# A change to a kernel

A Trainium2 kernel in raw Bass. Each change is traced through the code before it is run; then its result is given, and at the end why.

## The inputs

The reference program's inputs, by name, type and shape:

~~~text
x: float32 [50000, 96]
src: int32 [25000]
dst: int32 [25000]
edge_attr_4: float32 [25000, 4]
edge_attr_96: float32 [25000, 96]
L0_gnn_W_edge: float32 [96, 96]
L0_gnn_b_edge: float32 [96]
L0_gnn_eps: float32 []
L0_gnn_W1: float32 [96, 96]
L0_gnn_b1: float32 [96]
L0_gnn_W2: float32 [96, 96]
L0_gnn_b2: float32 [96]
L1_gnn_W_node: float32 [96, 96]
L1_gnn_b_node: float32 [96]
L1_gnn_g_node: float32 [96]
L1_gnn_beta_node: float32 [96]
L1_gnn_W_edge: float32 [4, 96]
L1_gnn_b_edge: float32 [96]
L1_gnn_g_edge: float32 [96]
L1_gnn_beta_edge: float32 [96]
L1_gnn_W_msg: float32 [288, 96]
L1_gnn_b_msg: float32 [96]
L1_gnn_g_msg: float32 [96]
L1_gnn_beta_msg: float32 [96]
~~~

## The kernel

This version passes the check below. Parts that the changes do not touch are left out, as marked.

~~~python
from contextlib import ExitStack
import concourse.bass as bass
from concourse import mybir
FP32 = mybir.dt.float32
BF16 = mybir.dt.bfloat16
INT32 = mybir.dt.int32
ALU = mybir.AluOpType
ACT = mybir.ActivationFunctionType
AX = mybir.AxisListType
P = 128
NODES, EDGES, C, CE = 50000, 25000, 96, 4
LN_EPS = BN_EPS = 1e-5
G = 4
W = G * P
NT = -(-NODES // W) * G
NG = NT // G
ET = -(-EDGES // P)
EG = ET // G
TILES = NT + 1
DUMP = NT - 1
EDGES_LAST = EDGES - (ET - 1) * P
EW_LAST = EDGES - (EG - 1) * W
NW_LAST = NODES - (NG - 1) * W
assert ET % G == 0 and G == 4 and DUMP * P >= NODES and NG == 2 * EG
C1 = C + 1
DEGREE, ONES, UROWS = C, C + 1, C + 2
ZN = 72
ZW = TILES * C1 // ZN
START = 4
def done(g):
    return g + 1 + START
def ago(g, n):
    return g + 1 + START - n
def landed(turn):
    return 16 * (turn + 1)
def pairs_landed(g, pair=0):
    return 16 * (g * 2 + pair)
class Step:
    def __init__(self, it, pos, unroll, count=None):
        self.it, self.pos, self.unroll, self.count = it, pos, unroll, count
    def group(self, lag):
        return self.it * self.unroll + (self.pos - lag)
    def slot(self, lag, depth=2):
        return (self.pos - lag) % depth
    def turn(self, lag, depth=2):
        return self.it * (self.unroll // depth) + (self.pos - lag) // depth
    def live(self, lag):
        return self.count is None or 0 <= self.group(lag) < self.count
    def last(self, lag):
        return self.count is not None and self.group(lag) == self.count - 1
    def again(self, lag, n=2):
        return self.count is None or self.group(lag) >= n
def run_steps(eng, count, lag, step, unroll):
    first, last = lag // unroll + 1, count // unroll
    for t in range(first * unroll):
        step(Step(t // unroll, t % unroll, unroll, count))
    with eng.Fori(first, last) as it:
        for pos in range(unroll):
            step(Step(it, pos, unroll))
    for t in range(last * unroll, count + lag):
        step(Step(t // unroll, t % unroll, unroll, count))
def settle_waits(eng, mark):
    eng.sem_inc(mark, 1)
class Phase:
    def __init__(self, nc, name):
        self.nc, self.name, self.stack = nc, name, ExitStack()
        self.counts = []
    def __enter__(self):
        self.stack.__enter__()
        return self
    def __exit__(self, *a):
        return self.stack.__exit__(*a)
    def sb(self, name, shape, dt=FP32):
        return self.stack.enter_context(self.nc.sbuf_tensor(f"{self.name}_{name}", shape, dt))
    def ps(self, name, shape, dt=FP32):
        return self.stack.enter_context(self.nc.psum_tensor(f"{self.name}_ps_{name}", shape, dt))
    def sem(self, name):
        return self.stack.enter_context(self.nc.semaphore(f"{self.name}_{name}"))
    def sems(self, name, n=2):
        return [self.sem(f"{name}{i}") for i in range(n)]
    def count(self, name):
        s = self.sem(name)
        self.counts.append(s)
        return s
    def prime(self, eng):
        for s in self.counts:
            eng.sem_inc(s, START)
class Kept:
    pass
def span(start, n):
    return slice(start, start + n) if isinstance(start, int) else bass.ds(start, n)
def tiles(g, n=G):
    return span(g * G, n)
def per_tile(a):
    return a.rearrange("p (t o) -> p t o", o=1).broadcast_to([P, a.shape[1], C])
def edge_phase_0(nc, d, k):
    with Phase(nc, "e0") as ph:
        xs = ph.sb("xs", [P, 4, G, C])
        eaT = ph.sb("eaT", [C1, 2, W])
        ea4T = ph.sb("ea4T", [CE, 2, W])
        dr = ph.sb("dst_row", [P, 2, W], INT32)
        h = ph.sb("h", [P, 2, G, C])
        msg = ph.sb("msg", [P, 2, G, C1])
        efT = ph.sb("efT", [C, 2, W])
        S = ph.sb("same_dst", [P, 2, G, 2 * P])
        tot = ph.sb("tot", [P, 2, G, C1])
        junk = ph.sb("junk", [P, G, 2 * P], BF16)
        first = ph.sb("first_mask", [P, 2, 2 * P])
        bn = ph.sb("bn", [P, 2, 3 * G, 2, 3])
        mean2 = ph.sb("mean2", [P, 2, 3 * G])
        dif = ph.sb("dif", [P, 2, 3 * G])
        sq = ph.sb("squares", [P, 2, 3 * G])
        dif2 = ph.sb("dif2", [P, 2, 3 * G])
        var4 = ph.sb("var4", [P, 2, 3 * G])
        sd = ph.sb("std", [P, 2, 3 * G])
        rs = ph.sb("rstd", [P, 2, 3 * G])
        nb = ph.sb("nbias", [P, 2, G])
        earlier = ph.sb("earlier", [P, 2, G])
        dup = ph.sb("dup", [P, 2, G])
        shift = ph.sb("shift", [P, 2, G])
        srci = ph.sb("src_i", [P, ET], INT32)
        dsti = ph.sb("dst_i", [P, ET], INT32)
        lo = ph.sb("lo", [P, ET], INT32)
        hi = ph.sb("hi", [P, ET], INT32)
        dump = ph.sb("dump_less_row", [P, ET])
        dumpi = ph.sb("dump_i", [P, G], INT32)
        dumpf = ph.sb("dump_f", [P, G])
        gidx = ph.sb("gather_idx", [P, 4, G], INT32)
        sidx = ph.sb("scatter_idx", [P, 2, G], INT32)
        zero = ph.sb("zero", [P, ZW])
        ps_pre = [ph.ps(f"pre{s}", [P, G, C]) for s in range(2)]
        ps_tot = [ph.ps(f"tot{s}", [P, G, C1]) for s in range(2)]
        ps_ef = [ph.ps(f"ef{s}", [C, W]) for s in range(2)]
        const_in, idx_in = ph.sem("const_in"), ph.sem("idx_in")
        zero_made, agg0_zeroed = ph.sem("zero_made"), ph.sem("agg0_zeroed")
        masks_made, masks_filled = ph.sem("masks_made"), ph.sem("masks_filled")
        rows_made, ones_made = ph.sem("rows_made"), ph.sem("ones_made")
        ea_in, ea4_in, dr_in, x_in = (ph.sems(n) for n in ("ea_in", "ea4_in", "dr_in", "x_in"))
        xs_in, scattered = ph.sems("xs_in", 4), ph.sems("scattered")
        gidx_made = ph.count("gidx_made")
        bn_made, halves_made, dif2_made, var_made = (ph.count(n) for n in ("bn_made", "halves_made", "dif2_made", "var_made"))
        std_made, rs_made, nb_made = ph.count("std_made"), ph.count("rs_made"), ph.count("nb_made")
        h_made, msg_made = ph.count("h_made"), ph.count("msg_made")
        S_made, earlier_made, dup_made = ph.count("S_made"), ph.count("earlier_made"), ph.count("dup_made")
        shift_made, srow_made, sidx_made = ph.count("shift_made"), ph.count("srow_made"), ph.count("sidx_made")
        pre_made, ef_made, tot_made = ph.count("pre_made"), ph.count("ef_made"), ph.count("tot_made")
        efr_made, efst_made, tot_out = ph.count("efr_made"), ph.count("efst_made"), ph.count("tot_out")
        pool_mark, dve_mark = ph.sem("pool_mark"), ph.sem("dve_mark")
        xrows = d["x"].rearrange("p t c -> (p t) c")
        aggrows = d["agg0"].rearrange("p t c -> (p t) c")
        LAG = 6
        def steps(eng, step):
            run_steps(eng, EG, LAG, step, 4)
        with nc.Block() as block:
            @block.sync
            def _(sp):
                sp.dma_start(srci[:, :], d["src_col"]).then_inc(idx_in, 16)
                sp.dma_start(dsti[:, :], d["dst_col"]).then_inc(idx_in, 16)
                for to, of in ((k.w_e0[:, :], d["w_e0"]), (k.w_ef[:, :], d["w_ef"]), (k.b_ef[:, :], d["b_ef"]),
                               (k.one_eps[:, :], d["eps"].broadcast_to([P, 1])),
                               (k.w1[:, :], d["w1"]), (k.b1[:, :], d["b1"]), (k.w2[:, :], d["w2"]),
                               (k.w_node[:, :], d["w_node"]), (k.b_node[:, :], d["b_node"]),
                               (k.w_msg[:, :, :], d["w_msg"].rearrange("a i o -> i a o")),
                               (k.b_msg[C:C1, :], d["b_msg"]), (k.bn_gb[:, :], d["bn_gb"])):
                    sp.dma_start(to, of).then_inc(const_in, 16)
                def step(t):
                    if t.live(0):
                        g, s = t.group(0), t.slot(0)
                        sp.wait_ge(ef_made, ago(g, 2))
                        sp.dma_start(ea4T[:, s, :], d["ea4T"][:, span(g * W, W)]).then_inc(ea4_in[s], 16)
                        sp.wait_ge(bn_made, ago(g, 2))
                        sp.dma_start(k.R[:, span(g * 2 * G, 2 * G), :], d["x"][:, span(g * 2 * G, 2 * G), :]).then_inc(x_in[s], 16)
                    if t.live(2):
                        g, s = t.group(2), t.slot(2)
                        sp.wait_ge(pre_made, ago(g, 2))
                        sp.dma_start(eaT[0:C, s, :], d["eaT"][:, span(g * W, W)]).then_inc(ea_in[s], 16)
                        sp.wait_ge(earlier_made, ago(g, 2))
                        sp.dma_start(dr[:, s, :], d["dst_row"][:, span(g * W, W)].broadcast_to([P, W])).then_inc(dr_in[s], 16)
                for t in range(2):
                    step(Step(0, t, 4, EG))
                sp.wait_ge(zero_made, 1)
                flat = d["agg0"].rearrange("p t c -> p (t c)")
                with sp.Fori(0, ZN) as i:
                    sp.dma_start(flat[:, bass.ds(i * ZW, ZW)], zero[:, :]).then_inc(agg0_zeroed, 16)
                sp.dma_start(flat[:, ZN * ZW:TILES * C1], zero[:, 0:TILES * C1 - ZN * ZW]).then_inc(agg0_zeroed, 16)
                for t in range(2, 4):
                    step(Step(0, t, 4, EG))
                with sp.Fori(1, EG // 4) as it:
                    for pos in range(4):
                        step(Step(it, pos, 4))
                for t in range(EG // 4 * 4, EG + 2):
                    step(Step(t // 4, t % 4, 4, EG))
            @block.gpsimd
            def _(pool):
                ph.prime(pool)
                pool.memset(zero[:, :], 0.0).then_inc(zero_made, 1)
                pool.memset(k.ident[:, :], 0.0).then_inc(masks_filled, 1)
                pool.memset(first[:, :, :], 1.0).then_inc(masks_filled, 1)
                pool.memset(msg[:, :, :, C:C1], 1.0).then_inc(ones_made, 1)
                pool.wait_ge(masks_filled, 2)
                pool.affine_select(out=k.ident[:, :], in_=k.ident[:, :], compare_op=ALU.not_equal, fill=1.0,
                                   base=0, pattern=[[-1, P]], channel_multiplier=1).then_inc(masks_made, 1)
                for u in range(2):
                    pool.affine_select(out=first[:, u, :], in_=first[:, u, :], compare_op=ALU.is_gt, fill=0.0,
                                       base=u * P, pattern=[[-1, 2 * P]], channel_multiplier=1).then_inc(masks_made, 1)
                for u in range(2):
                    pool.iota(dumpi[:, u:G:2], pattern=[[0, G // 2]], base=DUMP + u, channel_multiplier=TILES).then_inc(masks_made, 1)
                def gather(t, j):
                    s = t.slot(0, 4)
                    if j == 0:
                        pool.wait_ge(gidx_made, done(t.group(0)))
                        pool.wait_ge(h_made, ago(t.group(0), 4))
                        settle_waits(pool, pool_mark)
                    pool.indirect_dma_start(out=xs[:, s, j, :], out_offset=None, in_=xrows,
                                            in_offset=bass.IndirectOffsetOnAxis(ap=gidx[:, s, j:j + 1], axis=0)).then_inc(xs_in[s], 16)
                def scatter(t, j):
                    g = t.group(6)
                    if j == 0:
                        pool.wait_ge(tot_out, done(g))
                        pool.wait_ge(sidx_made, done(g))
                        if not t.again(6, 1):
                            pool.wait_ge(agg0_zeroed, 16 * (ZN + 1))
                    if j == 2 or j == 0 and t.again(6, 1):
                        for u in range(2):
                            pool.wait_ge(scattered[u], pairs_landed(g, j // 2))
                        settle_waits(pool, pool_mark)
                    pool.indirect_dma_start(out=aggrows, out_offset=bass.IndirectOffsetOnAxis(ap=sidx[:, t.slot(6), j:j + 1], axis=0),
                                            in_=tot[:, t.slot(6), j, :], in_offset=None, compute_op=ALU.add,
                                            bounds_check=P * TILES - 1, oob_is_err=True).then_inc(scattered[j % 2], 16)
                def step(t):
                    for half in range(2):
                        if t.live(6):
                            for j in (2 * half, 2 * half + 1):
                                scatter(t, j)
                        if t.live(0):
                            for j in (2 * half, 2 * half + 1):
                                gather(t, j)
                steps(pool, step)
                for u in range(2):
                    pool.wait_ge(scattered[u], pairs_landed(EG))
            @block.vector
            def _(dve):
                V = nc.vector
                V.memset(eaT[C:C1, :, :], 1.0).then_inc(ones_made, 1)
                dve.wait_ge(idx_in, 32)
                n = 0
                for of, to in ((srci, k.src_row), (dsti, k.dst_row)):
                    V.tensor_scalar(lo[:, :], of[:, :], P - 1, None, ALU.bitwise_and).then_inc(rows_made, 1)
                    V.tensor_scalar(hi[:, :], of[:, :], 7, None, ALU.logical_shift_right).then_inc(rows_made, 1)
                    dve.wait_ge(rows_made, n + 2)
                    V.scalar_tensor_tensor(to[:, :], lo[:, :], float(TILES), hi[:, :], ALU.mult, ALU.add).then_inc(rows_made, 1)
                    n += 3
                    dve.wait_ge(rows_made, n)
                V.tensor_copy(k.dst_f[:, :], dsti[:, :])
                dve.wait_ge(masks_made, 5)
                V.tensor_copy(dumpf[:, :], dumpi[:, :]).then_inc(rows_made, 1)
                dve.wait_ge(rows_made, n + 1)
                V.tensor_tensor(dump[:, :].rearrange("p (g j) -> p g j", j=G),
                                dumpf[:, :].rearrange("p (o j) -> p o j", o=1).broadcast_to([P, EG, G]),
                                k.dst_row[:, :].rearrange("p (g j) -> p g j", j=G), ALU.subtract).then_inc(rows_made, 1)
                dve.wait_ge(const_in, 16 * 12)
                V.tensor_scalar(k.one_eps[:, :], k.one_eps[:, :], 1.0, None, ALU.add)
                V.memset(k.ln_eps[:, :], LN_EPS).then_inc(rows_made, 1)
                dve.wait_ge(rows_made, n + 3)
                def step(t):
                    if t.live(0):
                        V.tensor_copy(gidx[:, t.slot(0, 4), :], k.src_row[:, tiles(t.group(0))]).then_inc(gidx_made, 1)
                    if t.live(3):
                        g, s = t.group(3), t.slot(3)
                        dve.wait_ge(std_made, done(g))
                        V.reciprocal(rs[:, s, :], sd[:, s, :]).then_inc(rs_made, 1)
                        dve.wait_ge(rs_made, done(g))
                        V.scalar_tensor_tensor(nb[:, s, :], mean2[:, s, 0:G], -0.5, rs[:, s, 0:G], ALU.mult, ALU.mult).then_inc(nb_made, 1)
                        V.tensor_scalar(k.mean[:, span(g * 2 * G, 2 * G)], mean2[:, s, G:3 * G], 0.5, None, ALU.mult)
                        V.tensor_scalar(k.rstd[:, span(g * 2 * G, 2 * G)], rs[:, s, G:3 * G], k.one_eps[:, :], None, ALU.mult)
                        dve.wait_ge(efr_made, done(g))
                        V.bn_stats(k.ef_bn[:, span(g, 1), :], efT[:, s, 0:EW_LAST if t.last(3) else W]).then_inc(efst_made, 1)
                    if t.live(5):
                        g, s = t.group(5), t.slot(5)
                        dve.wait_ge(srow_made, done(g))
                        if t.again(5):
                            for u in range(2):
                                dve.wait_ge(scattered[u], pairs_landed(g - 1))
                        settle_waits(dve, dve_mark)
                        V.tensor_copy(sidx[:, s, :], k.scatter_row[:, tiles(g)]).then_inc(sidx_made, 1)
                    if t.live(2):
                        g, s = t.group(2), t.slot(2)
                        dve.wait_ge(x_in[s], landed(t.turn(2)))
                        dve.wait_ge(xs_in[t.slot(2, 4)], 16 * G * (t.turn(2, 4) + 1))
                        for j in range(G):
                            V.bn_stats(bn[:, s, j, :, :], xs[:, t.slot(2, 4), j, :])
                        for j in range(2 * G):
                            last = V.bn_stats(bn[:, s, G + j, :, :], k.R[:, span(g * 2 * G + j, 1), :])
                        last.then_inc(bn_made, 1)
                    if t.live(4):
                        g, s = t.group(4), t.slot(4)
                        dve.wait_ge(dr_in[s], landed(t.turn(4)))
                        dve.wait_ge(tot_made, ago(g, 2))
                        for j in range(G):
                            pair = dr[:, s, (j // 2) * 2 * P:(j // 2 + 1) * 2 * P]
                            last = V.tensor_scalar(S[:, s, j, :], pair, k.dst_f[:, span(g * G + j, 1)], None, ALU.is_equal)
                        last.then_inc(S_made, 1)
                    if t.live(2):
                        g, s = t.group(2), t.slot(2)
                        dve.wait_ge(bn_made, done(g))
                        V.tensor_tensor(mean2[:, s, :], bn[:, s, :, 0, 1], bn[:, s, :, 1, 1], ALU.add)
                        V.tensor_tensor(dif[:, s, :], bn[:, s, :, 0, 1], bn[:, s, :, 1, 1], ALU.subtract)
                        V.tensor_tensor(sq[:, s, :], bn[:, s, :, 0, 2], bn[:, s, :, 1, 2], ALU.add).then_inc(halves_made, 1)
                        dve.wait_ge(halves_made, done(g))
                        V.tensor_tensor(dif2[:, s, :], dif[:, s, :], dif[:, s, :], ALU.mult).then_inc(dif2_made, 1)
                        dve.wait_ge(dif2_made, done(g))
                        V.scalar_tensor_tensor(var4[:, s, :], sq[:, s, :], 4.0 / C, dif2[:, s, :], ALU.mult, ALU.add).then_inc(var_made, 1)
                    if t.live(4):
                        g, s = t.group(4), t.slot(4)
                        for j in range(G):
                            n = (j % 2 + 1) * P
                            at = (j // 2) * 2 * P
                            last = V.scalar_tensor_tensor(junk[:, j, 0:n], dr[:, s, at:at + n], k.dst_f[:, span(g * G + j, 1)],
                                                          first[:, j % 2, 0:n], ALU.is_equal, ALU.mult, accum_out=earlier[:, s, j:j + 1])
                        last.then_inc(earlier_made, 1)
                        dve.wait_ge(earlier_made, done(g))
                        V.tensor_scalar(dup[:, s, :], earlier[:, s, :], 0.0, None, ALU.is_gt).then_inc(dup_made, 1)
                        dve.wait_ge(dup_made, done(g))
                        V.tensor_tensor(shift[:, s, :], dup[:, s, :], dump[:, tiles(g)], ALU.mult).then_inc(shift_made, 1)
                        dve.wait_ge(shift_made, done(g))
                        V.tensor_tensor(k.scatter_row[:, tiles(g)], shift[:, s, :], k.dst_row[:, tiles(g)], ALU.add).then_inc(srow_made, 1)
                steps(dve, step)
            @block.scalar
            def _(act):
                A = nc.scalar
                act.wait_ge(rows_made, 9)
                def step(t):
                    if t.live(4):
                        g, s = t.group(4), t.slot(4)
                        act.wait_ge(pre_made, done(g))
                        act.wait_ge(tot_made, ago(g, 2))
                        A.activation(msg[:, s, :, 0:C], ps_pre[s][:, :, :], ACT.Relu).then_inc(msg_made, 1)
                    if t.live(3):
                        g, s = t.group(3), t.slot(3)
                        act.wait_ge(nb_made, done(g))
                        act.wait_ge(pre_made, ago(g, 2))
                        for j in range(G):
                            last = A.activation(h[:, s, j, :], xs[:, t.slot(3, 4), j, :], ACT.Relu, bias=nb[:, s, j:j + 1], scale=rs[:, s, j:j + 1])
                        last.then_inc(h_made, 1)
                    if t.live(2):
                        g, s = t.group(2), t.slot(2)
                        act.wait_ge(ef_made, done(g))
                        act.wait_ge(efst_made, ago(g, 2))
                        A.activation(efT[:, s, :], ps_ef[s][:, :], ACT.Relu, bias=k.b_ef[:, :]).then_inc(efr_made, 1)
                        act.wait_ge(var_made, done(g))
                        act.wait_ge(rs_made, ago(g, 2))
                        A.activation(sd[:, s, :], var4[:, s, :], ACT.Sqrt, bias=k.ln_eps[:, :], scale=0.25).then_inc(std_made, 1)
                    if t.live(5):
                        g, s = t.group(5), t.slot(5)
                        act.wait_ge(tot_made, done(g))
                        if t.again(5):
                            for u in range(2):
                                act.wait_ge(scattered[u], pairs_landed(g - 1))
                        A.copy(tot[:, s, :, :], ps_tot[s][:, :, :]).then_inc(tot_out, 1)
                steps(act, step)
            @block.tensor
            def _(pe):
                T = nc.tensor
                pe.wait_ge(const_in, 16 * 12)
                pe.wait_ge(masks_made, 5)
                pe.wait_ge(ones_made, 2)
                def step(t):
                    if t.live(4):
                        g, s = t.group(4), t.slot(4)
                        pe.wait_ge(ea_in[s], landed(t.turn(4)))
                        pe.wait_ge(msg_made, ago(g, 2))
                        pe.wait_ge(h_made, done(g))
                        for j in range(G):
                            T.matmul(ps_pre[s][:, j, :], eaT[:, s, j * P:(j + 1) * P], k.w_e0[:, :], start=True, stop=False)
                            last = T.matmul(ps_pre[s][:, j, :], k.ident[:, :], h[:, s, j, :], start=False, stop=True)
                        last.then_inc(pre_made, 1)
                    if t.live(2):
                        g, s = t.group(2), t.slot(2)
                        pe.wait_ge(ea4_in[s], landed(t.turn(2)))
                        pe.wait_ge(efr_made, ago(g, 2))
                        T.matmul(ps_ef[s][:, :], k.w_ef[:, :], ea4T[:, s, :], start=True, stop=True).then_inc(ef_made, 1)
                    if t.live(5):
                        g, s = t.group(5), t.slot(5)
                        pe.wait_ge(S_made, done(g))
                        pe.wait_ge(msg_made, done(g))
                        pe.wait_ge(tot_out, ago(g, 2))
                        for j in range(G):
                            for u in range(2):
                                i = j // 2 * 2 + u
                                last = T.matmul(ps_tot[s][:, j, :], S[:, s, i, (j % 2) * P:(j % 2 + 1) * P], msg[:, s, i, :],
                                                start=(u == 0), stop=(u == 1))
                        last.then_inc(tot_made, 1)
                steps(pe, step)
def node_phase(nc, d, k):
    with Phase(nc, "n0") as ph:
# ... lines 396 to 404 left out
        h1 = ph.sb("h1", [P, 4, G, C])
        zero = ph.sb("zero", [P, 2 * G, C])
        efmv = ph.sb("ef_mean_var", [C, 2])
        efsd = ph.sb("ef_std", [C, 1])
# ... lines 409 to 424 left out
        LAG = 11
        def steps(eng, step):
            run_steps(eng, NG, LAG, step, 4)
        with nc.Block() as block:
            @block.sync
            def _(sp):
                sp.wait_ge(zero_made, 1)
                sp.dma_start(d["agg1"][:, NT:TILES, :], zero[:, 0:TILES - NT, :]).then_inc(agg1_zeroed, 16)
                sp.dma_start(d["h1"][:, NT:TILES, :], zero[:, 0:TILES - NT, :]).then_inc(agg1_zeroed, 16)
                def step(t):
                    if t.live(11):
                        g, s = t.group(11), t.slot(11, 4)
                        sp.wait_ge(h1_made[t.slot(11)], t.turn(11) + 1)
                        sp.dma_start(d["h1"][:, tiles(g), :], h1[:, s, :, :]).then_inc(h1_out[s], 16)
                    if t.live(0):
                        g, s = t.group(0), t.slot(0, 4)
                        sp.wait_ge(T_made, ago(g, 4))
                        sp.dma_start(agg[:, s, :, :], d["agg0"][:, tiles(g), :]).then_inc(agg_in[s], 16)
                        if t.pos % 2 == 0:
                            sp.dma_start(d["agg1"][:, tiles(g, 2 * G), :], zero[:, :, :]).then_inc(agg1_zeroed, 16)
                    if t.live(5):
                        g, s = t.group(5), t.slot(5)
                        sp.wait_ge(hhT_made, done(g))
                        sp.dma_start(d["uT"][DEGREE:UROWS, span(g * W, W)], hhT[DEGREE:UROWS, s, :]).then_inc(rows_out[s], 16)
# ... lines 449 to 455 left out
            def _(pool):
                ph.prime(pool)
                for out in h1_out + rows_out:
                    pool.sem_inc(out, 16)
                pool.memset(zero[:, :, :], 0.0).then_inc(zero_made, 1)
                def step(t):
                    if t.live(2):
                        g, s = t.group(2), t.slot(2, 4)
                        pool.wait_ge(h0_made, done(g))
                        pool.wait_ge(agg_in[s], landed(t.turn(2, 4)))
                        pool.tensor_tensor(agg[:, s, :, 0:C], h0[:, t.slot(2), :, :], agg[:, s, :, 0:C], ALU.add).then_inc(hh_made, 1)
                    if t.live(0):
                        g, s = t.group(0), t.slot(0)
                        pool.wait_ge(hh_made, ago(g, 2))
                        pool.tensor_tensor(h0[:, s, :, :], k.R[:, tiles(g), :], per_tile(k.mean[:, tiles(g)]), ALU.subtract).then_inc(less_made, 1)
                    if t.live(10) and not t.slot(10):
                        g, s = t.group(10), t.slot(10)
                        pool.wait_ge(relu_made, done(g))
                        pool.wait_ge(rs_made, done(g))
                        pool.tensor_tensor(h1[:, t.slot(10, 4), :, :], h1[:, t.slot(10, 4), :, :], per_tile(rs[:, s, :]), ALU.mult).then_inc(h1_made[s], 1)
                steps(pool, step)
            @block.scalar
            def _(act):
                A = nc.scalar
# ... lines 480 to 482 left out
                def step(t):
                    if t.live(9):
                        g, s = t.group(9), t.slot(9)
                        act.wait_ge(nm_made, done(g))
                        act.wait_ge(rs_made, ago(g, 2))
                        A.activation(sd[:, s, :], mv[:, s, :, 1], ACT.Sqrt, bias=k.ln_eps[:, :]).then_inc(std_made, 1)
                        act.wait_ge(h1_out[t.slot(9, 4)], landed(t.turn(9, 4)))
                        for j in range(G):
                            last = A.activation(h1[:, t.slot(9, 4), j, :], k.R[:, span(g * G + j, 1), :], ACT.Relu, bias=nm[:, s, j:j + 1])
                        last.then_inc(relu_made, 1)
                    if t.live(4):
                        g, s = t.group(4), t.slot(4)
                        act.wait_ge(T_made, done(g))
                        act.wait_ge(w1_made, ago(g, 2))
                        act.wait_ge(rows_out[s], landed(t.turn(4)))
                        A.copy(hhT[0:C1, s, :], ps_T[s][:, :]).then_inc(hhT_made, 1)
                    if t.live(6):
                        g, s = t.group(6), t.slot(6)
                        act.wait_ge(w1_made, done(g))
                        act.wait_ge(w2_made, ago(g, 2))
                        A.activation(r1T[0:C, s, :], ps_1[s][:, :], ACT.Relu, bias=k.b1[:, :]).then_inc(r1_made, 1)
                steps(act, step)
            @block.vector
            def _(dve):
                V = nc.vector
# ... lines 508 to 522 left out
                def step(t):
                    if t.live(8):
                        g, s = t.group(8), t.slot(8)
                        dve.wait_ge(w2_made, done(g))
                        V.tensor_tensor(k.R[:, tiles(g), :], ps_2[s][:, :, :], k.R[:, tiles(g), :], ALU.add).then_inc(x1_made, 1)
                    if t.live(1):
                        g, s = t.group(1), t.slot(1)
                        dve.wait_ge(less_made, done(g))
                        V.scalar_tensor_tensor(h0[:, s, :, :], h0[:, s, :, :], 0.0, per_tile(k.rstd[:, tiles(g)]), ALU.max, ALU.mult).then_inc(h0_made, 1)
                    if t.live(8):
                        g, s = t.group(8), t.slot(8)
                        dve.wait_ge(x1_made, done(g))
                        settle_waits(dve, dve_mark)
                        for j in range(G):
                            last = V.bn_stats(bn[:, s, j, :], k.R[:, span(g * G + j, 1), :])
                        last.then_inc(bn_made, 1)
                    if t.live(10):
                        g, s = t.group(10), t.slot(10)
                        dve.wait_ge(std_made, done(g))
                        if t.again(10):
                            dve.wait_ge(h1_made[s], t.turn(10))
                        V.reciprocal(rs[:, s, :], sd[:, s, :]).then_inc(rs_made, 1)
                    if t.live(8):
                        g, s = t.group(8), t.slot(8)
                        dve.wait_ge(bn_made, done(g))
                        dve.wait_ge(relu_made, ago(g, 2))
                        settle_waits(dve, dve_mark)
                        for j in range(G):
                            last = V.bn_aggr(mv[:, s, j, :], bn[:, s, j, :])
                        last.then_inc(mv_made, 1)
                    if t.live(10) and t.slot(10):
                        g, s = t.group(10), t.slot(10)
                        dve.wait_ge(relu_made, done(g))
                        dve.wait_ge(rs_made, done(g))
                        V.tensor_tensor(h1[:, t.slot(10, 4), :, :], h1[:, t.slot(10, 4), :, :], per_tile(rs[:, s, :]), ALU.mult).then_inc(h1_made[s], 1)
                    if t.live(8):
                        g, s = t.group(8), t.slot(8)
                        dve.wait_ge(mv_made, done(g))
                        V.tensor_scalar(nm[:, s, :], mv[:, s, :, 0], -1.0, None, ALU.mult).then_inc(nm_made, 1)
                steps(dve, step)
            @block.tensor
            def _(pe):
                T = nc.tensor
# ... lines 566 to 568 left out
                def step(t):
                    if t.live(7):
                        g, s = t.group(7), t.slot(7)
                        pe.wait_ge(r1_made, done(g))
                        pe.wait_ge(x1_made, ago(g, 2))
                        for j in range(G):
                            last = T.matmul(ps_2[s][:, j, :], r1T[:, s, j * P:(j + 1) * P], k.w2[:, :], start=True, stop=True)
                        last.then_inc(w2_made, 1)
                    if t.live(3):
                        g, s = t.group(3), t.slot(3)
                        pe.wait_ge(hh_made, done(g))
                        pe.wait_ge(hhT_made, ago(g, 2))
                        for j in range(G):
                            last = T.transpose(ps_T[s][:, j * P:(j + 1) * P], agg[:, t.slot(3, 4), j, :], k.ident[:, :])
                        last.then_inc(T_made, 1)
                    if t.live(5):
                        g, s = t.group(5), t.slot(5)
                        pe.wait_ge(hhT_made, done(g))
                        pe.wait_ge(r1_made, ago(g, 2))
                        T.matmul(ps_1[s][:, :], k.w1[:, :], hhT[0:C, s, :], start=True, stop=True).then_inc(w1_made, 1)
                steps(pe, step)
def edge_phase_1(nc, d, k):
    with Phase(nc, "e1") as ph:
# ... lines 592 to 599 left out
        S = ph.sb("same_dst", [P, 2, G, 2 * P])
# ... lines 601 to 627 left out
        LAG = 4
        def steps(eng, step):
            run_steps(eng, EG, LAG, step, 4)
        with nc.Block() as block:
            @block.sync
            def _(sp):
                def step(t):
                    if t.live(2):
                        for v in range(2):
                            u = t.group(2) * 2 + v
                            sp.wait_ge(uT_made, done(u))
                            sp.dma_start(d["uT"][0:C, span(u * W, W)], uT[:, v, :]).then_inc(uT_out[v], 16)
                    if t.live(0):
                        g, s = t.group(0), t.slot(0)
                        for v in range(2):
                            u = g * 2 + v
                            sp.wait_ge(hT_made, ago(u, 2))
                            sp.dma_start(h1[:, v, :, :], d["h1"][:, tiles(u), :]).then_inc(h1_in[v], 16)
                        sp.wait_ge(ef_made, ago(g, 2))
                        sp.dma_start(ea4T[:, s, :], d["ea4T"][:, span(g * W, W)]).then_inc(ea4_in[s], 16)
                        sp.wait_ge(S_made, ago(g, 2))
                        sp.dma_start(dr[:, s, :], d["dst_row"][:, span(g * W, W)].broadcast_to([P, W])).then_inc(dr_in[s], 16)
                steps(sp, step)
                for v in range(2):
                    sp.wait_ge(uT_out[v], landed(EG))
            @block.gpsimd
            def _(pool):
# ... lines 655 to 659 left out
                def gather(t, j):
                    g, s = t.group(0), t.slot(0, 4)
                    if j == 0:
                        pool.wait_ge(gidx_made, done(g))
                        pool.wait_ge(s_made, ago(g, 4))
                        pool.wait_ge(d_made, ago(g, 4))
                        settle_waits(pool, pool_mark)
                    for v, (to, got) in enumerate(((hs, hs_in), (hd, hd_in))):
                        pool.indirect_dma_start(out=to[:, s, j, :], out_offset=None, in_=hrows,
                                                in_offset=bass.IndirectOffsetOnAxis(ap=gidx[:, s, v, j:j + 1], axis=0)).then_inc(got[s], 16)
                def scatter(t, j):
                    g = t.group(4)
                    if j == 0:
                        pool.wait_ge(tot_out, done(g))
                        pool.wait_ge(sidx_made, done(g))
                    if j == 2 or j == 0 and t.again(4, 1):
                        for u in range(2):
                            pool.wait_ge(scattered[u], pairs_landed(g, j // 2))
                        settle_waits(pool, pool_mark)
                    pool.indirect_dma_start(out=aggrows, out_offset=bass.IndirectOffsetOnAxis(ap=sidx[:, t.slot(4), j:j + 1], axis=0),
                                            in_=tot[:, t.slot(4), j, :], in_offset=None, compute_op=ALU.add,
                                            bounds_check=P * TILES - 1, oob_is_err=True).then_inc(scattered[j % 2], 16)
                def step(t):
                    for half in range(2):
                        if t.live(0):
                            for j in (2 * half, 2 * half + 1):
                                gather(t, j)
                        if t.live(4):
                            for j in (2 * half, 2 * half + 1):
                                scatter(t, j)
                steps(pool, step)
                for u in range(2):
                    pool.wait_ge(scattered[u], pairs_landed(EG))
            @block.vector
            def _(dve):
                V = nc.vector
                V.memset(efT[C:C1, :], 1.0).then_inc(ones_made, 1)
                def indices(t):
                    g, s = t.group(0), t.slot(0, 4)
                    if t.again(0, 4):
                        dve.wait_ge(hs_in[s], 16 * G * t.turn(0, 4))
                        dve.wait_ge(hd_in[s], 16 * G * t.turn(0, 4))
                        settle_waits(dve, dve_mark)
                    V.tensor_copy(gidx[:, s, 0, :], k.src_row[:, tiles(g)])
                    V.tensor_copy(gidx[:, s, 1, :], k.dst_row[:, tiles(g)]).then_inc(gidx_made, 1)
                def step(t):
                    if t.live(0):
                        indices(t)
                    if t.live(2):
                        g, s = t.group(2), t.slot(2)
                        dve.wait_ge(d_made, done(g))
                        dve.wait_ge(m_made, ago(g, 1))
                        V.tensor_copy(hdT[:, :], ps_d[:, :]).then_inc(dT_out, 1)
                    if t.live(1):
                        for v in range(2):
                            u = t.group(1) * 2 + v
                            dve.wait_ge(hT_made, done(u))
                            dve.wait_ge(u_made, ago(u, 2))
                            V.tensor_copy(h1T[:, v, :], ps_hT[:, :]).then_inc(hT_out, 1)
                    if t.live(2):
                        dve.wait_ge(dr_in[s], landed(t.turn(2)))
                        dve.wait_ge(tot_made, ago(g, 2))
                        for j in range(G):
                            pair = dr[:, s, (j // 2) * 2 * P:(j // 2 + 1) * 2 * P]
                            last = V.tensor_scalar(S[:, s, j, :], pair, k.dst_f[:, span(g * G + j, 1)], None, ALU.is_equal)
                        last.then_inc(S_made, 1)
                    if t.live(3):
                        g, s = t.group(3), t.slot(3)
                        if t.again(3):
                            for u in range(2):
                                dve.wait_ge(scattered[u], pairs_landed(g - 1))
                        settle_waits(dve, dve_mark)
                        V.tensor_copy(sidx[:, s, :], k.scatter_row[:, tiles(g)]).then_inc(sidx_made, 1)
                    if t.live(1):
                        for v in range(2):
                            u = t.group(1) * 2 + v
                            dve.wait_ge(uT_made, done(u))
                            settle_waits(dve, dve_mark)
                            V.bn_stats(k.u_bn[:, span(u, 1), :], uT[:, v, 0:NW_LAST if v and t.last(1) else W]).then_inc(ubn_made, 1)
# ... lines 739 to 742 left out
            def _(act):
                A = nc.scalar
                def step(t):
                    if t.live(3):
                        g, s = t.group(3), t.slot(3)
                        act.wait_ge(m_made, done(g))
                        act.wait_ge(tot_made, ago(g, 2))
                        A.activation(msg[:, s, :, 0:C], ps_m[:, :, :], ACT.Relu).then_inc(msg_made, 1)
                    if t.live(2):
                        g = t.group(2)
                        act.wait_ge(s_made, done(g))
                        act.wait_ge(m_made, ago(g, 1))
                        A.copy(hsT[:, :], ps_s[:, :]).then_inc(sT_out, 1)
                        act.wait_ge(ef_made, done(g))
                        A.activation(efT[0:C, :], ps_ef[:, :], ACT.Relu, bias=k.b_ef[:, :]).then_inc(ef_out, 1)
                    if t.live(3):
                        g, s = t.group(3), t.slot(3)
                        act.wait_ge(tot_made, done(g))
                        if t.again(3):
                            for w in range(2):
                                act.wait_ge(scattered[w], pairs_landed(g - 1))
                        A.copy(tot[:, s, :, :], ps_tot[:, :, :]).then_inc(tot_out, 1)
                    if t.live(1):
                        for v in range(2):
                            u = t.group(1) * 2 + v
                            act.wait_ge(u_made, done(u))
                            act.wait_ge(ubn_made, ago(u, 2))
                            act.wait_ge(uT_out[v], landed(t.group(1)))
                            A.activation(uT[:, v, :], ps_u[:, :], ACT.Relu, bias=k.b_node[:, :]).then_inc(uT_made, 1)
                steps(act, step)
            @block.tensor
            def _(pe):
                T = nc.tensor
# ... lines 776 to 778 left out
                def transposes(to, of, s, made):
                    for j in range(G):
                        last = T.transpose(to[:, j * P:(j + 1) * P], of[:, s, j, :], k.ident[:, :])
                    last.then_inc(made, 1)
                def node_T(t, v):
                    u = t.group(1) * 2 + v
                    pe.wait_ge(h1_in[v], landed(t.group(1)))
                    pe.wait_ge(hT_out, ago(u, 1))
                    transposes(ps_hT, h1, v, hT_made)
                def node_mm(t, v):
                    u = t.group(1) * 2 + v
                    pe.wait_ge(hT_out, done(u))
                    pe.wait_ge(uT_made, ago(u, 1))
                    T.matmul(ps_u[:, :], k.w_node[:, :], h1T[:, v, :], start=True, stop=True).then_inc(u_made, 1)
                def step(t):
                    if t.live(3):
                        g, s = t.group(3), t.slot(3)
                        pe.wait_ge(sT_out, done(g))
                        pe.wait_ge(dT_out, done(g))
                        pe.wait_ge(ef_out, done(g))
                        pe.wait_ge(msg_made, ago(g, 1))
                        for j in range(G):
                            for n, (x, w) in enumerate(((hsT, k.w_msg[:, 0, :]), (hdT, k.w_msg[:, 1, :]), (efT, k.w_ef_msg[:, :]))):
                                last = T.matmul(ps_m[:, j, :], x[:, j * P:(j + 1) * P], w, start=(n == 0), stop=(n == 2))
                        last.then_inc(m_made, 1)
                    if t.live(2):
                        g, s = t.group(2), t.slot(2, 4)
                        pe.wait_ge(hs_in[s], 16 * G * (t.turn(2, 4) + 1))
                        pe.wait_ge(sT_out, ago(g, 1))
                        transposes(ps_s, hs, s, s_made)
                        pe.wait_ge(hd_in[s], 16 * G * (t.turn(2, 4) + 1))
                        pe.wait_ge(dT_out, ago(g, 1))
                        transposes(ps_d, hd, s, d_made)
                        pe.wait_ge(ea4_in[t.slot(2)], landed(t.turn(2)))
                        pe.wait_ge(ef_out, ago(g, 1))
                        T.matmul(ps_ef[:, :], k.w_ef[:, :], ea4T[:, t.slot(2), :], start=True, stop=True).then_inc(ef_made, 1)
                    if t.live(1):
                        node_T(t, 0)
                    if t.live(3):
                        g, s = t.group(3), t.slot(3)
                        pe.wait_ge(msg_made, done(g))
                        for j in range(G):
                            r = EDGES_LAST if j == G - 1 and t.last(3) else P
                            last = T.matmul(ps_gram[:, :], msg[0:r, s, j, 0:C], msg[0:r, s, j, :], start=False, stop=(r < P))
                        if t.last(3):
                            last.then_inc(gram_made, 1)
                        pe.wait_ge(S_made, done(g))
                        pe.wait_ge(tot_out, ago(g, 1))
                        for j in range(G):
                            for u in range(2):
                                i = j // 2 * 2 + u
                                last = T.matmul(ps_tot[:, j, :], S[:, s, i, (j % 2) * P:(j % 2 + 1) * P], msg[:, s, i, 0:C],
                                                start=(u == 0), stop=(u == 1))
                        last.then_inc(tot_made, 1)
                    if t.live(1):
                        node_T(t, 1)
                        for v in range(2):
                            node_mm(t, v)
                steps(pe, step)
def final_phase(nc, d, k):
    with Phase(nc, "f") as ph:
# ... lines 840 to 858 left out
        SETUP = 9
        LAG = 5
        def steps(eng, step):
            run_steps(eng, NG, LAG, step, 4)
        with nc.Block() as block:
            @block.sync
            def _(sp):
                def step(t):
                    if t.live(0):
                        g, s = t.group(0), t.slot(0, 4)
                        sp.wait_ge(y_made, ago(g, 4))
                        sp.dma_start(agg[:, s, :, :], d["agg1"][:, tiles(g), :]).then_inc(agg_in[s], 16)
                        sp.wait_ge(ps_made, ago(g, 4))
                        sp.dma_start(uT[:, s, :], d["uT"][:, span(g * W, W)]).then_inc(uT_in[s], 16)
                steps(sp, step)
            @block.gpsimd
            def _(pool):
                ph.prime(pool)
                for out in y_out:
                    pool.sem_inc(out, 16)
                def step(t):
                    if t.live(4):
                        g, s = t.group(4), t.slot(4, 4)
                        pool.wait_ge(sum_made, done(g))
                        pool.wait_ge(scaled, done(g))
                        pool.tensor_tensor(y[:, s, :, :], y[:, s, :, :], agg[:, s, :, :], ALU.add).then_inc(y_made, 1)
                steps(pool, step)
            @block.vector
            def _(dve):
                V = nc.vector
                n = 0
                def settle(ins):
                    nonlocal n
                    n += 1
                    ins.then_inc(setup, 1)
                    dve.wait_ge(setup, n)
# ... lines 895 to 914 left out
                def step(t):
                    if t.live(3):
                        g, s = t.group(3), t.slot(3, 4)
                        dve.wait_ge(ps_made, done(g))
                        dve.wait_ge(y_out[s], landed(t.turn(3, 4)))
                        V.tensor_tensor(y[:, s, :, :], ps_y[t.slot(3)][:, :, :], k.R[:, tiles(g), :], ALU.add).then_inc(sum_made, 1)
                    if t.live(2):
                        g, s = t.group(2), t.slot(2, 4)
                        dve.wait_ge(agg_in[s], landed(t.turn(2, 4)))
                        V.tensor_tensor(agg[:, s, :, :], agg[:, s, :, :], a_rows, ALU.mult).then_inc(scaled, 1)
                steps(dve, step)
            @block.scalar
            def _(act):
                A = nc.scalar
                act.wait_ge(setup, 4)
                A.activation(sd[:, :], st[:, :, 1], ACT.Sqrt, bias=k.ln_eps[0:C, :]).then_inc(std_made, 1)
                def step(t):
                    if t.live(5):
                        g, s = t.group(5), t.slot(5, 4)
                        act.wait_ge(y_made, done(g))
                        act.dma_start(d["out"][:, tiles(g), :], y[:, s, :, :]).then_inc(y_out[s], 16)
                steps(act, step)
                for s in range(4):
                    act.wait_ge(y_out[s], landed(-(-(NG - s) // 4)))
            @block.tensor
            def _(pe):
                T = nc.tensor
# ... lines 942 to 945 left out
                def step(t):
                    if t.live(2):
                        g, s = t.group(2), t.slot(2, 4)
                        pe.wait_ge(uT_in[s], landed(t.turn(2, 4)))
                        pe.wait_ge(sum_made, ago(g, 2))
                        for j in range(G):
                            last = T.matmul(ps_y[t.slot(2)][:, j, :], uT[:, s, j * P:(j + 1) * P], w[:, :], start=True, stop=True)
                        last.then_inc(ps_made, 1)
                steps(pe, step)
def gnn_kernel(nc, d):
    with Phase(nc, "all") as ph:
        k = Kept()
        k.R = ph.sb("x", [P, NT, C])
# ... lines 959 to 978 left out
        k.bn_gb = ph.sb("bn_gb", [C, 6])
        k.ef_bn = ph.sb("ef_bn", [C, EG, 6])
        k.u_bn = ph.sb("u_bn", [C, NG, 6])
        k.gram = ph.sb("gram", [C, C1])
# ... lines 983 to 986 left out
def kernel(x, src, dst, edge_attr_4, edge_attr_96, L0_gnn_W_edge, L0_gnn_b_edge, L0_gnn_eps, L0_gnn_W1, L0_gnn_b1,
           L0_gnn_W2, L0_gnn_b2, L1_gnn_W_node, L1_gnn_b_node, L1_gnn_g_node, L1_gnn_beta_node, L1_gnn_W_edge,
           L1_gnn_b_edge, L1_gnn_g_edge, L1_gnn_beta_edge, L1_gnn_W_msg, L1_gnn_b_msg, L1_gnn_g_msg, L1_gnn_beta_msg):
    import numpy as np
    from concourse import bacc
    from concourse.bass_utils import run_bass_kernel_spmd
    def table(a):
        padded = np.zeros((TILES * P, a.shape[1]), a.dtype)
        padded[:a.shape[0]] = a
        return np.ascontiguousarray(padded.reshape(TILES, P, -1).transpose(1, 0, 2))
    def edges(a, fill):
        padded = np.full(ET * P, fill, np.int32)
        padded[:EDGES] = a
        return padded
    def transposed(a):
        padded = np.zeros((a.shape[1], ET * P), a.dtype)
        padded[:, :EDGES] = np.asarray(a).T
        return padded
    def column(a):
        return np.asarray(a).reshape(-1, 1)
# ... lines 1007 to 1024 left out
    d = {n: nc.dram_tensor(f"in_{n}", a.shape, mybir.dt.from_np(a.dtype), kind="ExternalInput").ap()
         for n, a in arrays.items()}
    d["agg0"] = nc.dram_tensor("agg0", (P, TILES, C1), FP32, kind="Internal").ap()
    d["agg1"] = nc.dram_tensor("agg1", (P, TILES, C), FP32, kind="Internal").ap()
    d["h1"] = nc.dram_tensor("h1", (P, TILES, C), FP32, kind="Internal").ap()
    d["uT"] = nc.dram_tensor("uT", (UROWS, NT * P), FP32, kind="Internal").ap()
    d["out"] = nc.dram_tensor("out", (P, NT, C), FP32, kind="ExternalOutput").ap()
# ... lines 1032 to 1035 left out
~~~

## The check

Each version is built for the chip and then run in the instruction-level simulator with its race detector on. The run must end, and the outputs must be finite and agree with the reference within bounds. A version can fail by a data race, a semaphore race, a deadlock, NaN or inf, wrong values, a read of memory that it has not written, or a refusal by the build. The simulator fills memory that was never written with NaN and refuses most reads of bytes that still belong to an earlier tile.

## Change 1, to the kernel above

~~~diff
--- before.py
+++ after.py
@@ -176,16 +176,16 @@
                         sp.dma_start(eaT[0:C, s, :], d["eaT"][:, span(g * W, W)]).then_inc(ea_in[s], 16)
                         sp.wait_ge(earlier_made, ago(g, 2))
                         sp.dma_start(dr[:, s, :], d["dst_row"][:, span(g * W, W)].broadcast_to([P, W])).then_inc(dr_in[s], 16)
-                for t in range(2):
-                    step(Step(0, t, 4, EG))
+                flat = d["agg0"].rearrange("p t c -> p (t c)")
+                step(Step(0, 0, 4, EG))
+                step(Step(0, 1, 4, EG))
                 sp.wait_ge(zero_made, 1)
-                flat = d["agg0"].rearrange("p t c -> p (t c)")
-                with sp.Fori(0, ZN) as i:
-                    sp.dma_start(flat[:, bass.ds(i * ZW, ZW)], zero[:, :]).then_inc(agg0_zeroed, 16)
+                for t in range(2, 8):
+                    with sp.Fori((t - 2) * ZN // 6, (t - 1) * ZN // 6) as i:
+                        sp.dma_start(flat[:, bass.ds(i * ZW, ZW)], zero[:, :]).then_inc(agg0_zeroed, 16)
+                    step(Step(t // 4, t % 4, 4, EG))
                 sp.dma_start(flat[:, ZN * ZW:TILES * C1], zero[:, 0:TILES * C1 - ZN * ZW]).then_inc(agg0_zeroed, 16)
-                for t in range(2, 4):
-                    step(Step(0, t, 4, EG))
-                with sp.Fori(1, EG // 4) as it:
+                with sp.Fori(2, EG // 4) as it:
                     for pos in range(4):
                         step(Step(it, pos, 4))
                 for t in range(EG // 4 * 4, EG + 2):
~~~

### Trace

1. The diff, in order, all on the sync queue of `edge_phase_0`.
 - `flat` is bound earlier; it is only a view of `d["agg0"]`.
 - The loop `for t in range(2)` becomes two explicit calls, `step(Step(0, 0, 4, EG))` and `step(Step(0, 1, 4, EG))`.
 - One `Fori(0, ZN)` of zeroing DMAs becomes six `Fori` pieces, each followed by one step, for t = 2..7. Touched: `agg0`, `zero`, `agg0_zeroed`.
 - The tail zeroing DMA now follows step 7 instead of preceding step 2.
 - The steady `Fori` begins at 2 instead of 1.

2. Constants. NODES = 50000 and W = 512, so ceil(50000/512) = 98, NT = 392, NG = 98. ET = ceil(25000/128) = 196, EG = 49, TILES = 393, C1 = 97. TILES*C1 = 38121; ZW = 38121 // 72 = 529; 72*529 = 38088; the tail is 33 columns.

3. Piece bounds: (t-2)*72//6 gives 0, 12, 24, 36, 48, 60 and the ends 12 through 72. Precedence is left to right, so (t-2)*72 is divided by 6, exact each time. The pieces cover 0..71 once each. The tail covers 38088..38121. Total increments are 73 of 16, and the scatter waits for `16 * (ZN + 1)` = 1168. The count agrees.

4. Steps issued: 0, 1, then 2..7, then `Fori(2, 12)` with EG // 4 = 12, giving 8..47, then `range(48, 51)`. Each step from 0 to 50 appears once. Steps 4..7 were formerly `Step(it, pos, 4)` without count; now `Step(1, 0..3, 4, 49)`. For t = 4: group(0) = 1*4+0 = 4, slot(0) = 0, group(2) = 2, slot(2) = (0-2)%2 = 0. `live(0)` and `live(2)` hold for 4..7. The same DMAs result with integer indices; `span` takes an int as a plain slice.

5. Could the sync queue now block before the tail zeroing while something it needs waits on that zeroing? Step t waits, at lag 0, on `ef_made >= ago(t,2)` and `bn_made >= ago(t,2)`; at lag 2, on `pre_made >= ago(t-2,2)` and `earlier_made >= ago(t-2,2)`. Values include START = 4, so group g-2 must be done when g >= 2. For step 7: `ef_made` of group 5, `bn_made` of group 5, `pre_made` of group 3, `earlier_made` of group 3.
 The zeroing gates only `scatter(t, 0)` for group 0, at pool step 6, where `if not t.again(6, 1)` holds. In pool step 6, scatter(0,0) precedes gather of group 6. So before zeroing completes, the pool can issue gathers 0..5 only.

6. Does anything needed by sync step 7 depend on gather 6 or on a scatter?
 - `bn_made` of group 5 is produced in dve step 7 (lag 2) and needs `xs_in` of group 5: gather 5 is in pool step 5, before the block. It also needs `x_in` of group 5, issued in sync step 5.
 - dve reaches step 7 only after completing step 6, and in step 7 the blocks ahead of bn are: `gidx` of group 7; lag 3 for group 4; lag 5 for group 2.
 - The lag 5 block of group 2 waits `if t.again(5)`: `again(5)` has n = 2, so `group >= 2` holds at group 2. It then waits `scattered[u] >= pairs_landed(1)` = 16*2 = 32, i.e. the scatters of group 0 landed.
 So `bn_made` of group 5 in dve step 7 comes after a wait on group 0's scatters.

7. What does sync step 7 actually need? `ago(7, 2)` = 7+1+4-2 = 10; `done(5)` = 5+1+4 = 10. So `bn_made >= 10` requires group 5's bn, which is dve step 7. In that step the order in the code is: lag 0, lag 3, lag 5, lag 2. The lag 5 block sits before the lag 2 block, and the vector queue runs in order. Group 2's `dve.wait_ge(scattered[u], pairs_landed(g - 1))` with g = 2 therefore stands before `last.then_inc(bn_made, 1)` of group 5.

8. The scatter side. `scattered[0] >= 32` needs j = 0 and j = 2 of group 0. Scatter j = 0 of group 0 waits `agg0_zeroed >= 1168`. All 73 zeroing DMAs must land. By the time sync reaches step 7, the pieces for t = 2..7 have issued 72 DMAs (the piece for t = 7 precedes step 7), worth 1152. The tail DMA, the 73rd, is issued after step 7. So `agg0_zeroed` stops at 1152.
 Cycle: sync step 7 waits `bn_made >= 10`; vector step 7 waits `scattered >= 32`; the pool waits `agg0_zeroed >= 1168`; the tail DMA waits behind sync step 7.

9. Can an escape exist? Is sync step 7's first wait different: `ef_made >= 10`, group 5, PE step 7? PE step 7 runs lag 4 (group 3) first, which needs `h_made` of group 3, ACT step 6, and `ea_in` of group 3, sync step 5. Whether that passes does not matter, as the `bn_made` wait follows it in the same step. Could `bn_made` be incremented elsewhere? `prime` adds 4, and each dve lag 2 block adds 1: groups 0..4 give 9. The value 10 needs group 5. Nothing else prints an increment of `bn_made`.
 `scattered` is a plain `ph.sems`, not a `count`, so `prime` does not raise it. The scatters are its only source.

10. Does an earlier step hit it? Sync step 6 needs `bn_made` of group 4, produced in dve step 6; its lag 5 block is for group 1, where `again(5)` is false, so no scatter wait. Dve step 6 also needs `efr_made`, `std_made` of group 3 and `dr_in` of group 2 (sync step 4), all free of the scatter. Sync step 6's `earlier_made` is of group 2, dve step 6. It passes. Step 7 is the first stall.

11. The original order for contrast: the tail DMA was issued after step 1, with only `zero_made` ahead, so no such edge existed. Other hazards: the pieces write disjoint columns and read only `zero`, written before `zero_made`. No race comes from these.

12. Weighing: the counts, coverage and step set agree, but the tail zeroing is placed after a step whose `bn_made` wait depends, through vector and pool queues, on that same tail. All edges are printed and each queue takes its waits in order, so the stall holds on every schedule. The forecast is a deadlock at sync step 7.

Verdict before the run: it deadlocks (chance of passing: 3 in 100).

### Result

The version deadlocked.

~~~text
DeadlockException: Deadlock detected!
simulate(): machine quiescent with 5 timeline(s) still parked — deadlock:
  Core 0: SP waits for DVE, DVE waits for PL, PL waits for SP.
  The program has branches, so an instruction said to be still to come may never run.
  Core 0: SP is stuck at I-190 (DMACopy, kernel.py:172): e0_bn_made (Sem123) is 9 and must be >= 10. DVE I-1144 (BNStats, kernel.py:293) would add 1, but comes 14 instructions after I-1129, where DVE is stuck; 7 more instructions would add to it.
  Core 0: DVE is stuck at I-1129 (EventSemaphore, just before kernel.py:285): e0_scattered0 (Sem120) is 0 and must be >= 32. PL I-464 (DMACopy, kernel.py:227) would add 16, but comes 1 instruction after I-463, where PL is stuck; 25 more instructions would add to it.
  Core 0: PL is stuck at I-463 (RegisterMove, just before kernel.py:227): e0_agg0_zeroed (Sem103) is 1152 and must be >= 1168. SP I-195 (DMACopy, kernel.py:187) would add 16, but comes 3 instructions after I-190, where SP is stuck.
  Core 0: PE is stuck at I-2544 (EventSemaphore, just before kernel.py:390): e0_S_made (Sem132) is 7 and must be >= 8. DVE I-1150 (TensorScalarPtr, kernel.py:301) would add 1, but comes 19 instructions after I-1129, where DVE is stuck; 9 more instructions would add to it.
  Core 0: ACT is stuck at I-2200 (EventSemaphore, just before kernel.py:352): e0_var_made (Sem126) is 9 and must be >= 10. DVE I-1158 (TensorScalarPtr, kernel.py:312) would add 1, but comes 24 instructions after I-1129, where DVE is stuck; 7 more instructions would add to it.
~~~

## Trying a fix

Steps 7 and 8 found it: SP's I-190 is step 7's `bn_made` wait (9 of 10), DVE's I-1129 the `scattered` wait, and PL's 1152 of 1168 lacks only the tail DMA, I-195. The tail must precede step 7; before the pieces, it needs only `zero_made`.

~~~diff
--- before.py
+++ after.py
@@ -181,9 +181,9 @@
                 step(Step(0, 1, 4, EG))
                 sp.wait_ge(zero_made, 1)
+                sp.dma_start(flat[:, ZN * ZW:TILES * C1], zero[:, 0:TILES * C1 - ZN * ZW]).then_inc(agg0_zeroed, 16)
                 for t in range(2, 8):
                     with sp.Fori((t - 2) * ZN // 6, (t - 1) * ZN // 6) as i:
                         sp.dma_start(flat[:, bass.ds(i * ZW, ZW)], zero[:, :]).then_inc(agg0_zeroed, 16)
                     step(Step(t // 4, t % 4, 4, EG))
-                sp.dma_start(flat[:, ZN * ZW:TILES * C1], zero[:, 0:TILES * C1 - ZN * ZW]).then_inc(agg0_zeroed, 16)
                 with sp.Fori(2, EG // 4) as it:
                     for pos in range(4):
~~~

All 73 zeroing DMAs now stand before step 7, so `agg0_zeroed` reaches 1168 and group 0's scatters can run. Steps 2 to 6 need no scatter: group 1's copies skip that wait. The interleaving, the count and the disjoint columns stay. A later fault hidden by the stall is the remaining risk, but steps 8 to 50 issue the same DMAs under the same waits, so a pass is expected. Chance of passing: 95 in 100.

The patched version passed the check.

The pass confirms that the stall is gone and that no second fault stood behind it in the simulator; the patched version was not run on a chip. The patch cures the fault: with the tail ahead of the pieces, no zeroing DMA stands behind the step for t = 7. The six pieces stay interleaved with steps 2 to 7, and only the tail's place at the end of the zeroing is given up.

## Why change 1 failed

The rule comes from the code: each queue takes its waits in order, so a DMA issued after a wait cannot supply what that wait depends on through other queues. Before the change, all the zeroing was issued after step 1, behind waits that no scatter feeds. On a chip (not run) the same waits are unsatisfiable, which the Trainium skill's page on debugging hangs lists as a cause of hangs, so a chip would hang too.

The trace in hindsight. The forecast before the first run was right. Steps 7 and 8 decided it, and step 10 rightly made step 7 the first stall.

Step 9 left open whether the `ef_made` wait of step 7 passes. It does: SP is stuck on `bn_made`, which follows it, and PE is stuck at `S_made` 8, which is `done(3)` in its lag-5 block, so PE has gone on to step 8. The deciding lines were all printed, and the patched version's pass agrees with them.

To carry over. When a setup transfer that gates another queue is spread among pipelined steps, check that its last increment is issued before the first step whose waits depend, through the in-order queues, on the gated work.
